# A change to a kernel

A Trainium2 kernel in raw Bass. Each change is traced through the code before it is run; then its result is given, and at the end why.

## The inputs

From the reference program:

~~~python
kernel_name = 'mk_cond_resid_d2_seqx_r4_4a8c89'
_drawn_inputs = setup_inputs
def setup_inputs(seed: int=0):
    np.random.seed(seed)
    _w = jnp.asarray
    def _rec_inputs():
        import jax
        import jax.numpy as jnp
        _rk = jax.random.key(seed)
        x = -7.109e-05 + 0.9999 * jax.random.normal(jax.random.fold_in(_rk, 1), (128, 64, 512), jnp.float32)
        _lenS = 64 - jax.random.randint(jax.random.fold_in(_rk, 7), (128,), 0, max(1, 64 // 4) + 1, jnp.int32)
        _lenS2 = 64 - jax.random.randint(jax.random.fold_in(_rk, 8), (128,), 0, max(1, 64 // 4) + 1, jnp.int32)
        itok_B_0_7 = jax.random.randint(jax.random.fold_in(_rk, 11), (128,), 0, 8, jnp.int32)
        itok_B_1_198 = jax.random.randint(jax.random.fold_in(_rk, 12), (128,), 1, 199, jnp.int32)
        return (x, itok_B_0_7, itok_B_1_198)
    x, itok_B_0_7, itok_B_1_198 = _rec_inputs()
    def _L0_cond_setup():
        import jax, jax.numpy as jnp
        import numpy as np
        B, C, D, T, N_SUBJECTS = (128, 64, 64, 512, 8)
        key = jax.random.key(seed)
        kx, ks, kw = jax.random.split(key, 3)
        x = jax.random.normal(kx, (B, C, T), dtype=jnp.float32)
        subjects = jax.random.randint(ks, (B,), 0, N_SUBJECTS, dtype=jnp.int64)
        weights = jax.random.normal(kw, (N_SUBJECTS, C, D), dtype=jnp.float32) * (1.0 / C ** 0.5)
        return {'x': x, 'subjects': subjects, 'weights': weights}
    _L0_cond_all = _L0_cond_setup()
    _L0_cond_in = {k: v for k, v in _L0_cond_all.items() if k in ('weights',)}
    del _L0_cond_all
    def _L1_cond_setup():
        import jax, jax.numpy as jnp
        import numpy as np
        B, C, T = (128, 64, 512)
        S, D = (200, 64)
        key = jax.random.key(seed)
        k1, k2, k3 = jax.random.split(key, 3)
        x = jax.random.normal(k1, (B, C, T), dtype=jnp.float32)
        conditions = jax.random.randint(k2, (B,), 0, S, dtype=jnp.int64)
        weights = jax.random.normal(k3, (S, C, D), dtype=jnp.float32) / jnp.sqrt(jnp.float32(C))
        return {'x': x, 'conditions': conditions, 'weights': weights}
    _L1_cond_all = _L1_cond_setup()
    _L1_cond_in = {k: v for k, v in _L1_cond_all.items() if k in ('weights',)}
    del _L1_cond_all
    return {'x': x, 'itok_B_0_7': itok_B_0_7, 'itok_B_1_198': itok_B_1_198, 'L0_cond_weights': _L0_cond_in['weights'], 'L1_cond_weights': _L1_cond_in['weights']}
def setup_inputs(seed=0):
    import zlib
    import numpy as np
    out = dict(_drawn_inputs(seed))
    spreads = {}
    factors = {}
    for name, (base, spread) in spreads.items():
        noise = np.random.default_rng([zlib.crc32(name.encode()), seed]).standard_normal(out[name].shape)
        drawn = base * np.exp(spread * noise) if base else spread * noise
        out[name] = jnp.asarray(drawn.astype(out[name].dtype))
    for name, factor in factors.items():
        out[name] = (out[name] * factor).astype(out[name].dtype)
    return out
~~~

## The kernel

This version passes the check below.

~~~python
import concourse.bass as bass
from concourse import mybir
from contextlib import ExitStack
def kernel_body(
    nc: bass.Bass,
    x_dram: bass.AP,
    subject_dram: bass.AP,
    cond_dram: bass.AP,
    w0_dram: bass.AP,
    w1_dram: bass.AP,
    out_dram: bass.AP,
):
    fp32 = mybir.dt.float32
    i32 = mybir.dt.int32
    ALU = mybir.AluOpType
    B, C, T = x_dram.shape
    S0 = w0_dram.shape[0]
    P = 2 * C
    J = 2
    Q = C // J
    SLOT = 4
    SLOTS = B // SLOT
    UNIT = 2 * SLOT
    UNITS = B // UNIT
    BANK = 512
    assert B == P and T == BANK and UNIT * C == BANK
    ROWS = S0 * C // P
    BLOCKS = [(0, 1), (1, 3), (4, 4), (8, 4), (12, 4)]
    M_COLUMNS = 4
    M_RING = 8
    M_BANK = 6
    Y_RING = 3
    TURN = 8
    TURNS = C // TURN
    W1_RING = 4
    POOL = mybir.EngineType.Pool
    HALVES = [slice(0, C), slice(C, P)]
    QUARTERS = [slice(r * Q, (r + 1) * Q) for r in range(SLOT)]
    x_view = x_dram.rearrange("(s b) (p j) t -> (b p) s (j t)", b=SLOT, j=J)
    out_view = out_dram.rearrange("(p h) c t -> (h c) p t", h=2)
    ctx = ExitStack()
    with ctx:
        def sb(name, shape, dt):
            return ctx.enter_context(nc.sbuf_tensor(name, shape, dt))
        def sem(name):
            return ctx.enter_context(nc.semaphore(name))
        xy = sb("xy", [P, SLOTS, J * T], fp32)
        w0_rows = sb("w0_rows", [P, ROWS, C], fp32)
        w0t = sb("w0t", [P, S0 * C], fp32)
        w1_rows = sb("w1_rows", [B, C, C], fp32)
        w1 = sb("w1", [P, UNITS * SLOT, C], fp32)
        w0b = sb("w0b", [P, UNITS * SLOT, C], fp32)
        m = sb("m", [P, 2, M_RING, J, C], fp32)
        ident = sb("ident", [P, P], fp32)
        cond = sb("cond", [B, 1], i32)
        subjects = sb("subjects", [1, B], i32)
        psum = ctx.enter_context(nc.psum_tensor("psum", [P, 8, BANK], fp32))
        w0_psum = psum[0:C, 7, :]
        s_cond = sem("s_cond")
        s_subjects = sem("s_subjects")
        s_w0_rows = sem("s_w0_rows")
        s_gather = sem("s_gather")
        s_zeros = sem("s_zeros")
        s_ident = sem("s_ident")
        s_w0_turned = sem("s_w0_turned")
        s_w0t = sem("s_w0t")
        s_w1_plus = sem("s_w1_plus")
        s_w1_turned = sem("s_w1_turned")
        s_w1_v = sem("s_w1_v")
        s_w1_s = sem("s_w1_s")
        s_w0b = sem("s_w0b")
        s_m_psum = sem("s_m_psum")
        s_m_v = sem("s_m_v")
        s_m_s = sem("s_m_s")
        s_y_psum = sem("s_y_psum")
        s_y_v = sem("s_y_v")
        s_y_s = sem("s_y_s")
        s_x = [sem(f"s_x{n}") for n in range(UNITS)]
        s_out = [sem(f"s_out{n}") for n in range(UNITS)]
        block = ctx.enter_context(nc.Block())
        @block.sync
        def _(sp):
            for v in range(UNITS):
                sp.dma_start(xy[:, 2 * v:2 * v + 2, :], x_view[:, 2 * v:2 * v + 2, :]).then_inc(s_x[v], 16)
            for v in range(UNITS):
                sp.wait_ge(s_y_v, SLOT * (v + 1))
                sp.wait_ge(s_y_s, SLOT * (v + 1))
                sp.dma_start(out_view[:, SLOT * v:SLOT * (v + 1), :],
                             xy[:, 2 * v:2 * v + 2, :].rearrange("q s (h t) -> q (s h) t", h=2)
                             ).then_inc(s_out[v], 16)
            for v in range(UNITS):
                sp.wait_ge(s_out[v], 16)
        @block.gpsimd
        def _(pool):
            nc.gpsimd.memset(ident[:, :], 0.0).then_inc(s_zeros, 1)
            pool.wait_ge(s_zeros, 1)
            nc.gpsimd.affine_select(out=ident[:, :], in_=ident[:, :], compare_op=ALU.not_equal, fill=1.0,
                                    base=0, pattern=[[-1, P]], channel_multiplier=1).then_inc(s_ident, 1)
            pool.wait_ge(s_cond, 16)
            nc.gpsimd.indirect_dma_start(
                out=w1_rows[:, :, :].rearrange("b d e -> b (d e)"), out_offset=None,
                in_=w1_dram.rearrange("s d e -> s (d e)"),
                in_offset=bass.IndirectOffsetOnAxis(ap=cond[:, 0:1], axis=0)).then_inc(s_gather, 16)
            pool.wait_ge(s_subjects, 16)
            for first in range(0, B, 2 * UNIT):
                _, picked = nc.values_load_multi_w_load_instructions(
                    subjects[0:1, first:first + 2 * UNIT], engines=(POOL,), min_val=0, max_val=S0 - 1,
                    skip_runtime_bounds_check_because="subjects index the 8 matrices")
                if first == 0:
                    pool.wait_ge(s_gather, 16)
                    pool.wait_ge(s_w0t, 4)
                for n in range(2 * UNIT):
                    v, odd, r = (first + n) // UNIT, n // SLOT % 2, n % SLOT
                    nc.gpsimd.tensor_copy(w0b[HALVES[odd], v * SLOT + r, :],
                                          w0t[HALVES[odd], bass.ds(picked[n] * C, C)]).then_inc(s_w0b, 1)
        @block.tensor
        def _(pe):
            pe.wait_ge(s_ident, 1)
            pe.wait_ge(s_w0_rows, 16)
            for z in range(ROWS):
                last = nc.tensor.transpose(w0_psum[:, z * P:(z + 1) * P], w0_rows[:, z, :], ident[:, :])
            last.then_inc(s_w0_turned, 1)
            of = ident[:, :].rearrange("q (v o r) -> q o v r", o=2, r=SLOT)
            pe.wait_ge(s_w1_plus, 1)
            for n in range(TURNS):
                if n >= W1_RING:
                    before = n - W1_RING
                    pe.wait_ge((s_w1_v, s_w1_s)[before % 2], before // 2 + 1)
                for z in range(TURN):
                    for odd, rows in enumerate(HALVES):
                        last = nc.tensor.matmul(psum[rows, n % W1_RING, z * C:(z + 1) * C],
                                                w1_rows[:, :, n * TURN + z], of[:, odd, :, :],
                                                start=True, stop=True)
                last.then_inc(s_w1_turned, 1)
            def products(k):
                first, n = BLOCKS[k]
                pe.wait_ge(s_w0b, UNIT * (first + n))
                if k >= 1:
                    pe.wait_ge(s_m_v, k)
                    pe.wait_ge(s_m_s, k)
                for v in range(first, first + n):
                    for j in range(J):
                        for r in range(SLOT):
                            for odd, rows in enumerate(HALVES):
                                at = (v % M_COLUMNS * J + j) * C
                                last = nc.tensor.matmul(psum[QUARTERS[r], M_BANK + odd, at:at + C],
                                                        w0b[rows, v * SLOT + r, j * Q:(j + 1) * Q],
                                                        w1[rows, v * SLOT + r, :], start=True, stop=True)
                last.then_inc(s_m_psum, 1)
            def apply(k):
                first, n = BLOCKS[k]
                pe.wait_ge(s_m_v, k + 1)
                pe.wait_ge(s_m_s, k + 1)
                for v in range(first, first + n):
                    pe.wait_ge(s_x[v], 16)
                    for a in range(2):
                        step = 2 * v + a
                        if step >= Y_RING:
                            pe.wait_ge(s_y_v, 2 * (step - Y_RING + 1))
                            pe.wait_ge(s_y_s, 2 * (step - Y_RING + 1))
                        for j in range(J):
                            for h in range(2):
                                r = 2 * a + h
                                for odd, columns in enumerate(HALVES):
                                    last = nc.tensor.matmul(psum[columns, 2 * (step % Y_RING) + h, :],
                                                            m[QUARTERS[r], odd, v % M_RING, j, :],
                                                            xy[QUARTERS[r], 2 * v + odd, j * T:(j + 1) * T],
                                                            start=j == 0, stop=j == J - 1)
                        last.then_inc(s_y_psum, 1)
            pe.wait_ge(s_w1_v, TURNS // 2)
            pe.wait_ge(s_w1_s, TURNS // 2)
            products(0)
            for k in range(len(BLOCKS)):
                if k + 1 < len(BLOCKS):
                    products(k + 1)
                apply(k)
        def copy_w1(eng, copy, done, n):
            eng.wait_ge(s_w1_turned, n + 1)
            copy(w1[:, :, n * TURN:(n + 1) * TURN],
                 psum[:, n % W1_RING, :].rearrange("q (k p) -> q p k", k=TURN)).then_inc(done, 1)
        def copy_m(eng, copy, done, odd, k):
            first, n = BLOCKS[k]
            eng.wait_ge(s_m_psum, k + 1)
            if first + n > M_RING:
                eng.wait_ge(s_y_psum, 2 * (first + n - M_RING))
            at = first % M_COLUMNS * J * C
            copy(m[:, odd, first % M_RING:first % M_RING + n, :, :].rearrange("q v j e -> q (v j e)"),
                 psum[:, M_BANK + odd, at:at + n * J * C]).then_inc(done, 1)
        def copy_y(eng, copy, done, odd, step):
            v, a = step // 2, step % 2
            eng.wait_ge(s_y_psum, step + 1)
            if a == 0:
                eng.wait_ge(s_y_psum, step + 2)
            for h in range(2):
                copy(xy[HALVES[h], 2 * v + odd, a * T:(a + 1) * T],
                     psum[HALVES[odd], 2 * (step % Y_RING) + h, :]).then_inc(done, 1)
        def copies(eng, copy, w1_done, m_done, y_done, odd):
            for n in range(odd, TURNS, 2):
                copy_w1(eng, copy, w1_done, n)
            copy_m(eng, copy, m_done, odd, 0)
            copy_m(eng, copy, m_done, odd, 1)
            for k, (first, n) in enumerate(BLOCKS):
                for step in range(2 * first, 2 * (first + n)):
                    copy_y(eng, copy, y_done, odd, step)
                if k + 2 < len(BLOCKS):
                    copy_m(eng, copy, m_done, odd, k + 2)
        @block.vector
        def _(dve):
            dve.wait_ge(s_ident, 1)
            dve.wait_ge(s_w0_turned, 1)
            turned = w0_psum.rearrange("q (y j s k) -> q j s k y", y=J, j=J, s=S0)
            one = ident[0:C, 0:C].rearrange("q (o k y j) -> q j o k y", o=1, y=J, j=J)
            for rows in HALVES:
                for j in range(J):
                    nc.vector.tensor_tensor(
                        w0t[rows, :].rearrange("q (s j k y) -> q j s k y", s=S0, j=J, y=J)[:, j, :, :, :],
                        turned[:, j, :, :, :],
                        one[:, j, :, :, :].to_broadcast((C, S0, Q // J, J)), ALU.add).then_inc(s_w0t, 1)
            dve.wait_ge(s_gather, 16)
            diagonal = w1_rows[:, :, :].rearrange("b d e -> b (d e)")[:, ::C + 1]
            nc.vector.tensor_scalar_add(diagonal, diagonal, 1.0).then_inc(s_w1_plus, 1)
            copies(dve, nc.vector.tensor_copy, s_w1_v, s_m_v, s_y_v, 0)
        @block.scalar
        def _(act):
            act.dma_start(cond[:, :], cond_dram.rearrange("(b o) -> b o", o=1)).then_inc(s_cond, 16)
            act.dma_start(w0_rows[:, :, :], w0_dram.rearrange("s (k j) d -> (s k) j d", j=ROWS)
                          ).then_inc(s_w0_rows, 16)
            act.dma_start(subjects[:, :], subject_dram.rearrange("(o b) -> o b", o=1)).then_inc(s_subjects, 16)
            copies(act, nc.scalar.copy, s_w1_s, s_m_s, s_y_s, 1)
_INS = ['x', 'itok_B_0_7', 'itok_B_1_198', 'L0_cond_weights', 'L1_cond_weights']
_OUTS = [((128, 64, 512), 'float32')]
def kernel(**inputs):
    import numpy as _np
    import concourse.bacc as _bacc
    from concourse import mybir as _mybir
    from concourse.bass_utils import run_bass_kernel_spmd as _run
    nc = _bacc.Bacc("TRN2", target_bir_lowering=False, num_devices=1)
    arrays, args = {}, []
    for name in _INS:
        a = _np.ascontiguousarray(inputs[name])
        arrays[f"in_{name}_dram"] = a
        args.append(nc.dram_tensor(f"in_{name}_dram", a.shape, _mybir.dt.from_np(a.dtype), kind="ExternalInput").ap())
    for i, (shape, dtype) in enumerate(_OUTS):
        dt = _mybir.dt.from_np(_np.dtype(dtype))
        args.append(nc.dram_tensor(f"out_{i}_dram", shape, dt, kind="ExternalOutput").ap())
    kernel_body(nc, *args)
    r = _run(nc, [arrays], core_ids=[0])
    got = tuple(r.results[0][f"out_{i}_dram"] for i in range(len(_OUTS)))
    return got[0]
~~~

## The check

Each version is built for the chip and then run in the instruction-level simulator with its race detector on. The run must end, and the outputs must be finite and agree with the reference within bounds. A version can fail by a data race, a semaphore race, a deadlock, NaN or inf, wrong values, a read of memory that it has not written, or a refusal by the build. The simulator fills memory that was never written with NaN and refuses most reads of bytes that still belong to an earlier tile.

## Change 1, to the kernel above

~~~diff
--- before.py
+++ after.py
@@ -30,9 +30,9 @@
     M_RING = 8
     M_BANK = 6
     Y_RING = 3
-    TURN = 8
+    TURN = 4
     TURNS = C // TURN
-    W1_RING = 4
+    W1_RING = 6
     POOL = mybir.EngineType.Pool
     HALVES = [slice(0, C), slice(C, P)]
     QUARTERS = [slice(r * Q, (r + 1) * Q) for r in range(SLOT)]
@@ -60,6 +60,7 @@
         s_subjects = sem("s_subjects")
         s_w0_rows = sem("s_w0_rows")
         s_gather = sem("s_gather")
+        s_gather_sent = sem("s_gather_sent")
         s_zeros = sem("s_zeros")
         s_ident = sem("s_ident")
         s_w0_turned = sem("s_w0_turned")
@@ -77,16 +78,27 @@
         s_y_s = sem("s_y_s")
         s_x = [sem(f"s_x{n}") for n in range(UNITS)]
         s_out = [sem(f"s_out{n}") for n in range(UNITS)]
+        def y_place(v):
+            if v == 0:
+                return w1_rows[:, 0:2 * J * T // C, :].rearrange("q (s a) e -> q s (a e)", s=2)
+            return xy[:, 2 * v - 2:2 * v, :]
         block = ctx.enter_context(nc.Block())
         @block.sync
         def _(sp):
-            for v in range(UNITS):
-                sp.dma_start(xy[:, 2 * v:2 * v + 2, :], x_view[:, 2 * v:2 * v + 2, :]).then_inc(s_x[v], 16)
+            def load(s, n):
+                sp.dma_start(xy[:, s:s + n, :], x_view[:, s:s + n, :]).then_inc(s_x[s // 2], 16)
+            sp.dma_start(cond[:, :], cond_dram.rearrange("(b o) -> b o", o=1)).then_inc(s_cond, 16)
+            load(0, 2)
+            load(2, 1)
+            sp.wait_ge(s_gather_sent, 1)
+            load(3, 1)
+            for v in range(2, UNITS):
+                load(2 * v, 2)
             for v in range(UNITS):
                 sp.wait_ge(s_y_v, SLOT * (v + 1))
                 sp.wait_ge(s_y_s, SLOT * (v + 1))
                 sp.dma_start(out_view[:, SLOT * v:SLOT * (v + 1), :],
-                             xy[:, 2 * v:2 * v + 2, :].rearrange("q s (h t) -> q (s h) t", h=2)
+                             y_place(v).rearrange("q s (h t) -> q (s h) t", h=2)
                              ).then_inc(s_out[v], 16)
             for v in range(UNITS):
                 sp.wait_ge(s_out[v], 16)
@@ -100,7 +112,8 @@
             nc.gpsimd.indirect_dma_start(
                 out=w1_rows[:, :, :].rearrange("b d e -> b (d e)"), out_offset=None,
                 in_=w1_dram.rearrange("s d e -> s (d e)"),
-                in_offset=bass.IndirectOffsetOnAxis(ap=cond[:, 0:1], axis=0)).then_inc(s_gather, 16)
+                in_offset=bass.IndirectOffsetOnAxis(ap=cond[:, 0:1], axis=0),
+                engine_sem=s_gather_sent).then_inc(s_gather, 16)
             pool.wait_ge(s_subjects, 16)
             for first in range(0, B, 2 * UNIT):
                 _, picked = nc.values_load_multi_w_load_instructions(
@@ -120,17 +133,14 @@
             for z in range(ROWS):
                 last = nc.tensor.transpose(w0_psum[:, z * P:(z + 1) * P], w0_rows[:, z, :], ident[:, :])
             last.then_inc(s_w0_turned, 1)
-            of = ident[:, :].rearrange("q (v o r) -> q o v r", o=2, r=SLOT)
             pe.wait_ge(s_w1_plus, 1)
             for n in range(TURNS):
                 if n >= W1_RING:
                     before = n - W1_RING
-                    pe.wait_ge((s_w1_v, s_w1_s)[before % 2], before // 2 + 1)
+                    pe.wait_ge((s_w1_v, s_w1_s)[before % 2], 2 * (before // 2 + 1))
                 for z in range(TURN):
-                    for odd, rows in enumerate(HALVES):
-                        last = nc.tensor.matmul(psum[rows, n % W1_RING, z * C:(z + 1) * C],
-                                                w1_rows[:, :, n * TURN + z], of[:, odd, :, :],
-                                                start=True, stop=True)
+                    last = nc.tensor.transpose(psum[0:C, n % W1_RING, z * B:(z + 1) * B],
+                                               w1_rows[:, :, n * TURN + z], ident[:, :])
                 last.then_inc(s_w1_turned, 1)
             def products(k):
                 first, n = BLOCKS[k]
@@ -152,7 +162,7 @@
                 pe.wait_ge(s_m_v, k + 1)
                 pe.wait_ge(s_m_s, k + 1)
                 for v in range(first, first + n):
-                    pe.wait_ge(s_x[v], 16)
+                    pe.wait_ge(s_x[v], 32 if v == 1 else 16)
                     for a in range(2):
                         step = 2 * v + a
                         if step >= Y_RING:
@@ -167,8 +177,8 @@
                                                             xy[QUARTERS[r], 2 * v + odd, j * T:(j + 1) * T],
                                                             start=j == 0, stop=j == J - 1)
                         last.then_inc(s_y_psum, 1)
-            pe.wait_ge(s_w1_v, TURNS // 2)
-            pe.wait_ge(s_w1_s, TURNS // 2)
+            pe.wait_ge(s_w1_v, TURNS)
+            pe.wait_ge(s_w1_s, TURNS)
             products(0)
             for k in range(len(BLOCKS)):
                 if k + 1 < len(BLOCKS):
@@ -176,8 +186,10 @@
                 apply(k)
         def copy_w1(eng, copy, done, n):
             eng.wait_ge(s_w1_turned, n + 1)
-            copy(w1[:, :, n * TURN:(n + 1) * TURN],
-                 psum[:, n % W1_RING, :].rearrange("q (k p) -> q p k", k=TURN)).then_inc(done, 1)
+            turned = psum[0:C, n % W1_RING, :].rearrange("q (k v o r) -> q o v r k", k=TURN, o=2, r=SLOT)
+            for odd, rows in enumerate(HALVES):
+                copy(w1[rows, :, n * TURN:(n + 1) * TURN].rearrange("q (v r) k -> q v r k", r=SLOT),
+                     turned[:, odd, :, :, :]).then_inc(done, 1)
         def copy_m(eng, copy, done, odd, k):
             first, n = BLOCKS[k]
             eng.wait_ge(s_m_psum, k + 1)
@@ -189,10 +201,8 @@
         def copy_y(eng, copy, done, odd, step):
             v, a = step // 2, step % 2
             eng.wait_ge(s_y_psum, step + 1)
-            if a == 0:
-                eng.wait_ge(s_y_psum, step + 2)
             for h in range(2):
-                copy(xy[HALVES[h], 2 * v + odd, a * T:(a + 1) * T],
+                copy(y_place(v)[HALVES[h], odd, a * T:(a + 1) * T],
                      psum[HALVES[odd], 2 * (step % Y_RING) + h, :]).then_inc(done, 1)
         def copies(eng, copy, w1_done, m_done, y_done, odd):
             for n in range(odd, TURNS, 2):
@@ -222,7 +232,6 @@
             copies(dve, nc.vector.tensor_copy, s_w1_v, s_m_v, s_y_v, 0)
         @block.scalar
         def _(act):
-            act.dma_start(cond[:, :], cond_dram.rearrange("(b o) -> b o", o=1)).then_inc(s_cond, 16)
             act.dma_start(w0_rows[:, :, :], w0_dram.rearrange("s (k j) d -> (s k) j d", j=ROWS)
                           ).then_inc(s_w0_rows, 16)
             act.dma_start(subjects[:, :], subject_dram.rearrange("(o b) -> o b", o=1)).then_inc(s_subjects, 16)
~~~

### Trace

1. The hunks in order.
- `TURN = 4`, `W1_RING = 6`: `TURNS` becomes 16, and the w1 ring covers PSUM banks 0..5.
- New semaphore `s_gather_sent`.
- New `y_place(v)`: unit 0 goes to `w1_rows[:, 0:32, :]`, unit v ≥ 1 to `xy` slots 2v−2 and 2v−1.
- Sync: the `cond` load moves here; unit 1 of x is split into `load(2, 1)` and `load(3, 1)`, both on `s_x[1]`, with a wait on `s_gather_sent` between them; stores read `y_place(v)`.
- Gather: gains `engine_sem=s_gather_sent`.
- PE: w1 matmuls become transposes into `psum[0:C, n % 6, ...]`; the ring wait is doubled.
- `apply`: waits `s_x[1] >= 32`.
- Waits before `products(0)` become `TURNS`.
- `copy_w1`: two copies per turn, two increments.
- `copy_y`: the `step + 2` wait goes; the target is `y_place(v)`.
- Scalar: the `cond` load is removed.

2. Transposes. The input `w1_rows[:, :, n*4+z]` is [128 b, 64 d], the output `psum[0:64, n%6, z*128:(z+1)*128]` is [64, 128]; four fill 512 fp32 columns, one bank. The type is fp32 in and out, TensorE reads SBUF and writes PSUM, all legal. Result: psum[d, z·128 + b] = w1_rows[b, d, 4n+z]. Bank 7, `w0_psum`, is outside banks 0..5. The diagonal add is ahead through `pe.wait_ge(s_w1_plus, 1)`, which follows `dve.wait_ge(s_gather, 16)`.

3. Layout of `copy_w1`. `"q (k v o r) -> q o v r k"` with k=4, o=2, r=4 gives v = 512/32 = 16, and column k·128 + 8v + 4o + r, so b = 8v + 4o + r. The destination `w1[rows, (v r), 4n+k]` has shape [64, 16, 4, 4], as the source has. So w1[64·odd + d, 4v+r, e] = w1_rows[8v+4·odd+r, d, e]. `products` contracts over the partition of `w1[rows, ...]` against `w0b[rows, ...]`, whose partition is the d of the first layer, and its batch `first + n` is also 8v + 4·odd + r. The two agree. The old matmul had `w1_rows[:, :, e]` as the stationary operand, so d was on the partitions there too.

4. Is the copy from PSUM partitions 0..63 to SBUF partitions 64..127 legal? It has one input and one output, each with its partitions in dim 0 and three free dims; the `w0t` add already writes `rows` 64..127 from PSUM partitions 0..63 with one more operand. The quadrant hang needs two SBUF inputs, and this copy has none.

5. Ring counts. Vector copies even turns, scalar odd turns, and each turn adds 2. Turn 6: before = 0, wait `s_w1_v >= 2`, both copies of bank 0 done. Turn 7: before = 1, `s_w1_s >= 2`. Turn 11: before = 5, `s_w1_s >= 6`, turns 1, 3, 5. Turn 15: before = 9, `s_w1_s >= 10`, turns 1..9, and 9 % 6 = 15 % 6 = 3. Each engine does 8 turns × 2 = 16 = `TURNS`, so the last waits are met exactly. They also free banks 0..5 before the first Y matmul and complete `w1` before `products(0)`. Each bank is read by one engine per turn, so no two engines meet in a bank.

6. `s_x[1]`. Can two DMAs on one semaphore meet a wait early? The Trainium skill, "DMA: Bandwidth & Descriptors", warns that an intermediate count with two DMAs in flight proves nothing. The only wait is `pe.wait_ge(s_x[v], 32 if v == 1 else 16)`, and 32 is the sum of both, so both slots have landed. For v ≥ 2, `load(2 * v, 2)` increments `s_x[v]`, and `load(0, 2)` increments `s_x[0]`.

7. `s_gather_sent`. Sync issues the `cond` load first, Pool waits `s_cond >= 16` and issues the gather, and Sync waits `s_gather_sent >= 1`. No cycle exists, as Pool needs nothing that Sync issues later. The wait guards no data: `load(3, 1)` writes fresh bytes of `xy`. The lines that define `engine_sem` and its increment are not printed, and the Trainium skill does not say; nothing printed shows a refusal or a second incrementer.

8. Unit 0 into `w1_rows`. `0:2*J*T//C` is 0:32, and 32 × 64 = 2048 = 2 × 1024 elements, shape [128, 2, 1024]. Can the Y copies overwrite rows still being read? The readers are the PE transposes. `copy_y` for step 0 waits `s_y_psum >= 1`, raised by a matmul behind `pe.wait_ge(s_w1_v, TURNS)` and `pe.wait_ge(s_w1_s, TURNS)`; the copies of turn 15 waited `s_w1_turned >= 16`. That chain orders all transposes, the gather and the diagonal add before the write. Vector writes s = 0, scalar s = 1, both halves and both a, so all bytes that the store of unit 0 reads are rewritten before `s_y_v >= 4` and `s_y_s >= 4`.

9. The removed `step + 2` wait. It kept the copy at a = 0 from overwriting x that step a = 1 still read. The copy for unit v now writes slots 2v−2 and 2v−1, the x of unit v−1, read by steps 2v−2 and 2v−1. `eng.wait_ge(s_y_psum, step + 1)` with step ≥ 2v means steps 0..2v are complete; the Trainium skill, "TensorE: Matmul & The Clock Gate", states that matmuls start and end in program order. For v = 1: step 2 waits 3, slots 0 and 1 were last read at step 1. For v = 15: step 30 waits 31, slots 28 and 29 were last read at step 29. Steps of unit v read slots 2v and 2v+1, which this copy leaves alone. The load of slot 2v−2 is ordered ahead by the PE wait on `s_x[v-1]`.

10. Does a later write hit a slot being stored? Each place is written by one unit only: unit v+1 writes slots 2v and 2v+1, while the store of v reads 2v−2 and 2v−1. The earlier contents were x, never stored. The store waits `SLOT * (v + 1)` on both engines, 2 steps × 2 copies per unit, unchanged; for v = 15 that is 64, the full count.

11. Y ring and deadlock. Step 3 waits `s_y_v >= 2`, the copies of step 0, which now need only `s_y_psum >= 1`. A removed wait adds no cycle. Vector reads `HALVES[0]` and scalar `HALVES[1]` of a bank, different quadrants, while PE writes the banks of the next step: step 0 uses banks 0 and 1, step 1 banks 2 and 3, step 2 banks 4 and 5. All loads are issued before the first store wait. `start=j == 0` clears the written-bits that the transposes left, per bank and quadrant. No allocation changes.

12. No fault follows from the printed lines. The riskiest new access is the in-place write of `y_place(v)` over the x of unit v−1, closed by `eng.wait_ge(s_y_psum, step + 1)`; next is the reuse of `w1_rows`, closed by `pe.wait_ge(s_w1_v, TURNS)` and its scalar twin. The open point is the behaviour of `engine_sem`, which is unprinted. The version is expected to pass.

Verdict before the run: it passes the check (chance of passing: 85 in 100).

### Result

The version passed the check. It also gave the right result on a Trainium2 chip.

## Why change 1 passed

A near version failed with a data race:

~~~text
PsumBankConflict: PSUM bank conflict (core 0): Activation READ(psum) and the earlier DVE READ(psum) both use PSUM bank 0, partitions 0-31, and nothing orders them: the earlier instruction is DVE instruction #6 and engine Activation is only synchronized with DVE instructions through #5.
Prior Instruction I-2142 : DVE TensorCopy wait:S[s_w1_turned]>=1 out=[dt.float32@w1_set:[[4096, 64], [64, 64], [1, 8]]] in=[dt.float32@psum_set:[[4096, 64], [8, 16], [1, 4], [128, 8]]]  update:S[s_w1_v]++1
[cut]
~~~

From that version to this one:

~~~diff
--- before.py
+++ after.py
@@ -31,7 +31,7 @@
     M_BANK = 6
     Y_RING = 3
-    TURN = 8
+    TURN = 4
     TURNS = C // TURN
-    W1_RING = 3
+    W1_RING = 6
     POOL = mybir.EngineType.Pool
     HALVES = [slice(0, C), slice(C, P)]
@@ -137,9 +137,8 @@
             for n in range(TURNS):
                 if n >= W1_RING:
-                    pe.wait_ge(s_w1_v, n - W1_RING + 1)
-                    pe.wait_ge(s_w1_s, n - W1_RING + 1)
+                    before = n - W1_RING
+                    pe.wait_ge((s_w1_v, s_w1_s)[before % 2], 2 * (before // 2 + 1))
                 for z in range(TURN):
-                    bank = 2 * (n % W1_RING) + z // 4
-                    last = nc.tensor.transpose(psum[0:C, bank, (z % 4) * B:(z % 4 + 1) * B],
+                    last = nc.tensor.transpose(psum[0:C, n % W1_RING, z * B:(z + 1) * B],
                                                w1_rows[:, :, n * TURN + z], ident[:, :])
                 last.then_inc(s_w1_turned, 1)
@@ -186,10 +185,10 @@
                     products(k + 1)
                 apply(k)
-        def copy_w1(eng, copy, done, odd, n):
+        def copy_w1(eng, copy, done, n):
             eng.wait_ge(s_w1_turned, n + 1)
-            bank = 2 * (n % W1_RING)
-            turned = psum[0:C, bank:bank + 2, :].rearrange("q y (k v o r) -> q o v r (y k)", k=4, o=2, r=SLOT)
-            copy(w1[HALVES[odd], :, n * TURN:(n + 1) * TURN].rearrange("q (v r) k -> q v r k", r=SLOT),
-                 turned[:, odd, :, :, :]).then_inc(done, 1)
+            turned = psum[0:C, n % W1_RING, :].rearrange("q (k v o r) -> q o v r k", k=TURN, o=2, r=SLOT)
+            for odd, rows in enumerate(HALVES):
+                copy(w1[rows, :, n * TURN:(n + 1) * TURN].rearrange("q (v r) k -> q v r k", r=SLOT),
+                     turned[:, odd, :, :, :]).then_inc(done, 1)
         def copy_m(eng, copy, done, odd, k):
             first, n = BLOCKS[k]
@@ -207,6 +206,6 @@
                      psum[HALVES[odd], 2 * (step % Y_RING) + h, :]).then_inc(done, 1)
         def copies(eng, copy, w1_done, m_done, y_done, odd):
-            for n in range(TURNS):
-                copy_w1(eng, copy, w1_done, odd, n)
+            for n in range(odd, TURNS, 2):
+                copy_w1(eng, copy, w1_done, n)
             copy_m(eng, copy, m_done, odd, 0)
             copy_m(eng, copy, m_done, odd, 1)
~~~

The place most open to a fault is the evacuation of the w1 transposes. They now write only `psum[0:C, ...]`, so both halves of `w1` come from PSUM partitions 0..63. In the kernel before the change each bank was also read by one engine per turn.

The near version split the work by half: `for n in range(TURNS)` ran on both engines, and each read its own half of the columns, `turned[:, odd, :, :, :]`, of `psum[0:C, bank:bank + 2, :]` after the same `eng.wait_ge(s_w1_turned, n + 1)`. At turn 0 VectorE and ScalarE both read bank 0 with nothing between them. The message names this: I-2142 waits `s_w1_turned >= 1`, and the Activation read meets it in bank 0, partitions 0-31. The Trainium skill, "PSUM — Partial Sum Buffer", states the same rule: two engines on one bank and quadrant at once collide, reads against reads included.

Here `for n in range(odd, TURNS, 2)` gives each turn to one engine, which makes both copies inside `for odd, rows in enumerate(HALVES)`. With `W1_RING = 6` even, VectorE reads banks 0, 2, 4 and ScalarE banks 1, 3, 5 on every turn. The refill by TensorE waits `2 * (before // 2 + 1)`, both copies of turn n−6: at turn 6, `s_w1_v >= 2`.

The trace in hindsight. Step 5 decided it: it counted the doubled ring waits correctly and noted that "each bank is read by one engine per turn", the property the near version lacked. Step 12 ranked the `y_place(v)` writes as the riskiest and left this place out of its ranking. Step 7 rested on the unprinted definition of `engine_sem`; the result settles that the build accepts it and that the wait on `s_gather_sent` is met. Step 4 leaned partly on the existing `w0t` add for the copy into partitions 64..127; the right result on the chip settles that doubt.

To carry over. When a change moves PSUM results onto fewer partitions or redistributes their evacuation between VectorE and ScalarE, list bank and quadrant for each engine per turn. Two unordered reads of one bank and quadrant by two engines collide as a write and a read do.
